# Staging of attention outputs for the first query chunk in idle SBUF regions, and filler order of chunk 5

A Trainium2 kernel in raw Bass for eight cores, reviewed for correctness before it was run.

## The reference

~~~python
import numpy as np
import jax
import jax.numpy as jnp
def _softmax(x, axis=-1):
    return jax.nn.softmax(x, axis=axis)
def _gelu(x):
    return jax.nn.gelu(x, approximate=True)
def _silu(x):
    return jax.nn.silu(x)
def _sigmoid(x):
    return jax.nn.sigmoid(x)
def _layernorm(x, axis=-1, eps=1e-5):
    m = jnp.mean(x, axis=axis, keepdims=True)
    v = jnp.var(x, axis=axis, keepdims=True)
    return (x - m) / jnp.sqrt(v + eps)
def _scatter_add(tgt, idx, src, axis=0):
    return tgt.at[idx].add(src)
def _segment_sum(src, seg, n):
    return jax.ops.segment_sum(src, seg, n)
kernel_name = 'mk_seq_postln_d1_jaxref_1024_d42590'
def setup_inputs(seed: int = 0):
    np.random.seed(seed)
    _w = jnp.asarray
    def _L0_attn_setup():
        import jax, jax.numpy as jnp
        import numpy as np
        NUM_HEADS = 16
        NEG = -1000000000.0
        def _split_heads(t, h):
            *lead, s, hd = t.shape
            return jnp.swapaxes(t.reshape(*lead, s, h, hd // h), -3, -2)
        key = jax.random.key(seed)
        ks = jax.random.split(key, 5)
        B, S, D = (4, 2048, 1024)
        scale = 1.0 / np.sqrt(D)
        return {'x': jax.random.normal(ks[0], (B, S, D), dtype=jnp.float32), 'WQ': jax.random.normal(ks[1], (D, D), dtype=jnp.float32) * scale, 'WK': jax.random.normal(ks[2], (D, D), dtype=jnp.float32) * scale, 'WV': jax.random.normal(ks[3], (D, D), dtype=jnp.float32) * scale, 'WO': jax.random.normal(ks[4], (D, D), dtype=jnp.float32) * scale}
    _L0_attn_in = _L0_attn_setup()
    def _L0_ffn_setup():
        import jax, jax.numpy as jnp
        import numpy as np
        EPS_RMS = 1e-06
        EPS_ACT = 1e-05
        def simple_rms_norm(x):
            ms = jnp.mean(jnp.square(x), axis=-1, keepdims=True)
            return x * jax.lax.rsqrt(ms + EPS_RMS)
        def activation_quant(x):
            absmax = jnp.max(jnp.abs(jax.lax.stop_gradient(x)), axis=-1, keepdims=True)
            scale = 127.0 / jnp.clip(absmax, EPS_ACT, None)
            q = jnp.clip(jnp.round(x * scale), -128.0, 127.0) / scale
            return x + jax.lax.stop_gradient(q - x)
        key = jax.random.key(seed)
        k1, k2, k3 = jax.random.split(key, 3)
        B, S, D_IN, D_OUT = (8, 8192, 1024, 1024)
        x = jax.random.normal(k1, (B, S, D_IN), dtype=jnp.float32)
        w_int8 = jax.random.randint(k2, (D_OUT, D_IN), -128, 128, dtype=jnp.int32)
        weight_scale = jnp.float32(127.0 / 0.06)
        bias = jax.random.normal(k3, (D_OUT,), dtype=jnp.float32) * 0.01
        return {'x': x, 'w_int8': w_int8, 'weight_scale': weight_scale, 'bias': bias}
    _L0_ffn_in = _L0_ffn_setup()
    _d = {
        "L0_attn_x": _L0_attn_in["x"],
        "L0_attn_WQ": _L0_attn_in["WQ"],
        "L0_attn_WK": _L0_attn_in["WK"],
        "L0_attn_WV": _L0_attn_in["WV"],
        "L0_attn_WO": _L0_attn_in["WO"],
        "L0_ffn_w_int8": _L0_ffn_in["w_int8"],
        "L0_ffn_weight_scale": _L0_ffn_in["weight_scale"],
        "L0_ffn_bias": _L0_ffn_in["bias"],
    }
    _x0 = _d["L0_attn_x"]
    _d["L0_attn_x"] = jax.random.normal(jax.random.fold_in(jax.random.key(seed), 1), (16, 2048, 1024), dtype=_x0.dtype)
    del _x0
    return _d
def reference(L0_attn_x, L0_attn_WQ, L0_attn_WK, L0_attn_WV, L0_attn_WO, L0_ffn_w_int8, L0_ffn_weight_scale, L0_ffn_bias):
    def _L0_attn_ref(x, WQ, WK, WV, WO):
        import jax, jax.numpy as jnp
        import numpy as np
        NUM_HEADS = 16
        NEG = -1000000000.0
        def _split_heads(t, h):
            *lead, s, hd = t.shape
            return jnp.swapaxes(t.reshape(*lead, s, h, hd // h), -3, -2)
        h = NUM_HEADS
        S = x.shape[-2]
        Q = _split_heads(x @ WQ.T, h)
        K = _split_heads(x @ WK.T, h)
        V = _split_heads(x @ WV.T, h)
        dk = Q.shape[-1]
        scores = jnp.einsum('bhqd,bhkd->bhqk', Q, K) / jnp.sqrt(jnp.float32(dk))
        causal = jnp.tril(jnp.ones((S, S), dtype=bool))
        scores = jnp.where(causal, scores, NEG)
        m = jnp.max(scores, axis=-1, keepdims=True)
        e = jnp.exp(scores - m)
        attn = e / jnp.sum(e, axis=-1, keepdims=True)
        out = jnp.einsum('bhqk,bhkd->bhqd', attn, V)
        out = jnp.swapaxes(out, -3, -2).reshape(*x.shape[:-1], -1)
        return out @ WO.T
    def _L0_ffn_ref(x, w_int8, weight_scale, bias):
        import jax, jax.numpy as jnp
        import numpy as np
        EPS_RMS = 1e-06
        EPS_ACT = 1e-05
        def simple_rms_norm(x):
            ms = jnp.mean(jnp.square(x), axis=-1, keepdims=True)
            return x * jax.lax.rsqrt(ms + EPS_RMS)
        def activation_quant(x):
            absmax = jnp.max(jnp.abs(jax.lax.stop_gradient(x)), axis=-1, keepdims=True)
            scale = 127.0 / jnp.clip(absmax, EPS_ACT, None)
            q = jnp.clip(jnp.round(x * scale), -128.0, 127.0) / scale
            return x + jax.lax.stop_gradient(q - x)
        w_deq = w_int8.astype(jnp.float32) * (1.0 / weight_scale) * weight_scale ** 0 * weight_scale
        w_deq = w_int8.astype(jnp.float32) * weight_scale
        x_norm = simple_rms_norm(x)
        x_q = activation_quant(x_norm)
        return jnp.einsum('bsd,od->bso', x_q, w_deq) + bias
    x = L0_attn_x
    x = _layernorm(x + _L0_attn_ref(x, L0_attn_WQ, L0_attn_WK, L0_attn_WV, L0_attn_WO), axis=-1)
    x = _layernorm(x + _L0_ffn_ref(x, L0_ffn_w_int8, L0_ffn_weight_scale, L0_ffn_bias), axis=-1)
    return x
~~~

## The kernel before

This version passed the check below.

Parts that the change does not touch are left out, as marked.

~~~python
import numpy as np
from contextlib import ExitStack
import concourse.bass as bass
import concourse.mybir as mybir
from concourse.bass_utils import run_bass_kernel_spmd
F32 = mybir.dt.float32
F16 = mybir.dt.float16
BF16 = mybir.dt.bfloat16
I32 = mybir.dt.int32
AF = mybir.ActivationFunctionType
ALU = mybir.AluOpType
AX = mybir.AxisListType
NCORE = 8
BPC = 2
S = 2048
D = 1024
EXP_SHIFT = -15.0
RNE = 1536.0
NCH = 8
NZ = 4
VS = 66
BASE = 16512
SIZES = (("wq", 16384), ("wk", 16384), ("wv", 16384), ("wo", 16384),
         ("w8", 16384), ("kt", 32768), ("vx", 33792), ("xt", 8192),
         ("qo", 16384), ("pt", 8192), ("os", 2048), ("z", 4096 * NZ),
         ("q16", 2048), ("qt8", 4096), ("bias", 4096), ("mask", 256),
         ("iot", 512), ("sm", 1024))
OFF = {}
_o = BASE
for _n, _s in SIZES:
    OFF[_n] = _o
    _o += _s
assert _o <= 229344, _o
class Filler:
    def __init__(self, name, ns, ready, pieces, done):
        self.name = name
        self.ns = ns
        self.ready = ready
        self.pieces = pieces
        self.done = done
def build_nc():
    nc = bass.Bass("TRN2", target_bir_lowering=False)
    x_h = nc.dram_tensor("x", [BPC, S, D], F32, kind="ExternalInput")
    xt_h = nc.dram_tensor("xt", [BPC, D, S], F32, kind="ExternalInput")
    wq_h = nc.dram_tensor("wqt", [D, D], F32, kind="ExternalInput")
    wk_h = nc.dram_tensor("wkt", [D, D], F32, kind="ExternalInput")
    wv_h = nc.dram_tensor("wvt", [D, D], F32, kind="ExternalInput")
    wo_h = nc.dram_tensor("wot", [D, D], F32, kind="ExternalInput")
    w8_h = nc.dram_tensor("w8t", [D, D], I32, kind="ExternalInput")
    ws_h = nc.dram_tensor("wsc", [1, 1], F32, kind="ExternalInput")
    bias_h = nc.dram_tensor("bias", [1, D], F32, kind="ExternalInput")
    y_h = nc.dram_tensor("y", [BPC, S, D], F32, kind="ExternalOutput")
    with ExitStack() as ctx:
        e = ctx.enter_context
        def at(name, shape, dtype, key, skip=0):
            return nc.alloc_sbuf_tensor_at(name, shape, dtype,
                                           offset=OFF[key] + skip)
        WQ = at("WQ", [128, 8192], BF16, "wq")
        WK = at("WK", [128, 8192], BF16, "wk")
        WV = at("WV", [128, 8192], BF16, "wv")
        WO = at("WO", [128, 8192], BF16, "wo")
        W8 = at("W8", [128, 8192], BF16, "w8")
        KT = at("KT", [128, 16384], BF16, "kt")
        VX = at("VX", [128, 16 * 16 * VS], BF16, "vx")
        XT0 = at("XT0", [128, 4096], BF16, "vx", 12 * 16 * VS * 2)
        XT1 = at("XT1", [128, 4096], BF16, "xt")
        QO = at("QO", [128, 8192], BF16, "qo")
        PT = at("PT", [128, 4096], BF16, "pt")
        OS = at("OS", [128, 1024], BF16, "os")
        Z = at("Z", [128, NZ * 1024], F32, "z")
        Q16 = at("Q16", [128, 1024], F16, "q16")
        QB = at("QB", [128, 1024], BF16, "q16")
        QT8 = at("QT8", [128, 2048], BF16, "qt8")
        BIAS = at("BIAS", [128, 1024], F32, "bias")
        MASK = at("MASK", [128, 128], BF16, "mask")
        IOT = at("IOT", [128, 128], I32, "iot")
        SM = at("SM", [128, 256], F32, "sm")
        EB = SM[:, 160:161]
        WS127 = SM[:, 161:162]
        WSB = SM[:, 162:163]
        NHALF = SM[:, 164:166]
        RINV = SM[:, 168:184]
        ps = e(nc.psum_tensor("ps", [128, 4096], F32))
        sem = {k: e(nc.semaphore("sem_" + k)) for k in
               ("t", "v", "s", "m", "x0a", "x0b", "xt", "xv", "wo", "w8", "cb", "bi")}
        for j in range(4):
            sem["wk%d" % j] = e(nc.semaphore("sem_wk%d" % j))
            sem["wq%d" % j] = e(nc.semaphore("sem_wq%d" % j))
        for j in range(2):
            sem["wv%d" % j] = e(nc.semaphore("sem_wv%d" % j))
            sem["ot%d" % j] = e(nc.semaphore("sem_ot%d" % j))
        sem["tr"] = e(nc.semaphore("sem_tr"))
        for j in range(NZ):
            sem["xl%d" % j] = e(nc.semaphore("sem_xl%d" % j))
            sem["ys%d" % j] = e(nc.semaphore("sem_ys%d" % j))
        block = e(nc.Block())
        ops = {k: [] for k in ("t", "v", "s", "g", "y")}
        count = {k: 0 for k in sem}
        known = {k: {} for k in ops}
        def emit(engine, fn):
            ops[engine].append(fn)
        def bump(key, n=1):
            count[key] += n
            return (key, count[key])
        def wait(engine, *toks):
            for key, val in toks:
                if known[engine].get(key, 0) >= val:
                    continue
                known[engine][key] = val
                emit(engine, lambda eng, s=sem[key], val=val:
                     eng.wait_ge(s, val))
        def ap(t, off, *dims):
            return bass.AP(t, off, [list(d) for d in dims])
        def wslice(w_h, W, c0, c1, key):
            def f(eng):
                src = ap(w_h, c0, (D, 128), (128 * D, 8), (1, c1 - c0))
                dst = ap(W, c0, (8192, 128), (1024, 8), (1, c1 - c0))
                eng.dma_start(dst, src).then_inc(sem[key], 16)
            emit("g", f)
            return bump(key, 16)
        def xt_load(dst_t, g, k0, k1, key):
            b, qc = g // 4, g % 4
            def f(eng):
                src = ap(xt_h, b * D * S + k0 * 128 * S + qc * 512,
                         (S, 128), (128 * S, k1 - k0), (1, 512))
                dst = ap(dst_t, k0 * 512, (4096, 128), (512, k1 - k0),
                         (1, 512))
                eng.dma_start(dst, src).then_inc(sem[key], 16)
            emit("g", f)
            return bump(key, 16)
        tok_xt = {}
        tok_w = {}
        x0a = xt_load(XT0, 0, 0, 4, "x0a")
        tok_w["k", 0] = wslice(wk_h, WK, 0, 256, "wk0")
        x0b = xt_load(XT0, 0, 4, 8, "x0b")
        tok_w["q", 0] = wslice(wq_h, WQ, 0, 256, "wq0")
        tok_xt[0] = (x0a, x0b)
        for j in range(1, 4):
            tok_w["k", j] = wslice(wk_h, WK, 256 * j, 256 * j + 256,
                                   "wk%d" % j)
            tok_w["q", j] = wslice(wq_h, WQ, 256 * j, 256 * j + 256,
                                   "wq%d" % j)
        for j in range(2):
            tok_w["v", j] = wslice(wv_h, WV, 512 * j, 512 * j + 512,
                                   "wv%d" % j)
        tok_xt[1] = (xt_load(XT1, 1, 0, 8, "xt"),)
        tok_w["o"] = wslice(wo_h, WO, 0, 1024, "wo")
        tok_w["8"] = wslice(w8_h, W8, 0, 1024, "w8")
        def f(eng):
            eng.iota(IOT[:, :], [[1, 128]],
                     channel_multiplier=-1).then_inc(sem["m"], 1)
        emit("g", f)
        tok_iota = bump("m")
        def f(eng):
            eng.dma_start(WSB, ap(ws_h, 0, (0, 128), (1, 1))
                          ).then_inc(sem["cb"], 16)
        emit("y", f)
        tok_cb = bump("cb", 16)
        def f(eng):
            eng.memset(EB, EXP_SHIFT)
            eng.memset(NHALF, -0.5)
            eng.memset(ap(VX, 64, (256 * VS, 128), (VS, 12 * 16), (1, 1)),
                       1.0).then_inc(sem["v"], 1)
        emit("v", f)
        tok_const = bump("v")
        wait("v", tok_cb, tok_iota)
        def f(eng):
            eng.tensor_single_scalar(MASK[:, :], IOT[:, :], 0.0, ALU.is_ge)
            eng.tensor_scalar(WS127, WSB, 1.0 / 127.0, None,
                              ALU.mult).then_inc(sem["v"], 1)
        consts_fn = f
        ops["v"], vhead = [], ops["v"]
        st = {"now": 0.0, "debt": 0.0, "evac": 0, "open": None, "dve": 0.0,
# ... lines 174 to 178 left out
        def spend(ns):
            st["now"] += ns
            while True:
# ... lines 182 to 186 left out
                x[2]()
            while (bg and st["now"] >= st["hold"]
                   and (st["dve"] <= st["now"] or len(bg) > 12)):
                cost, fn = bg.pop(0)
                dve_load(cost)
# ... lines 192 to 204 left out
        def open_bank(fl):
            n = min((0, 1), key=lambda k: bank_time[k])
            wait("t", *bank_free[n])
            return [fl, n, list(fl.pieces(n))]
# ... lines 209 to 240 left out
        def force(name):
            if st["open"] is not None and st["open"][0].name == name:
                while st["open"] is not None:
                    step()
# ... lines 245 to 271 left out
        def evac_engine(g):
# ... lines 273 to 275 left out
            if g < 0:
                return "s" if i % 2 else "v"
            if qc == 0:
                return "s"
            if qc == 1:
                return "s" if i % 2 else "v"
            return "v"
        def copy_out(engine, dst, src, key):
            if engine == "s":
                emit("s", lambda eng: eng.copy(dst, src).then_inc(
                    sem["s"], 1))
            else:
                dve_load(750.0)
                emit("v", lambda eng: eng.tensor_copy(dst, src).then_inc(
# ... lines 290 to 294 left out
        def xt_of(g):
            return XT0 if g in in_v else XT1
        def proj_filler(which, g, i):
            W = WQ if which == "q" else WK
            X = xt_of(g)
# ... lines 300 to 306 left out
            def done(n):
                en = evac_engine(state["g"])
                if which == "q":
                    sl = (g * 8 + i) % 16
                    dst = QO[:, sl * 512:sl * 512 + 512]
                else:
                    c0 = i * 2048 + (g % 4) * 512
                    dst = KT[:, c0:c0 + 512]
                wait(en, t_tok())
                tok = copy_out(en, dst, bank_of(n), en)
                (tok_q if which == "q" else tok_k)[g, i] = tok
                proj_left[g] -= 1
                if proj_left[g] == 0:
# ... lines 320 to 322 left out
            def ready():
                if g not in tok_xt:
                    return False
                if which == "q" and g >= 2:
                    return wo_left.get(g - 2, 8) == 0
                if which == "k" and g == 4:
                    return state["s_done"].get(3, -1) >= i
                return True
            return Filler((which, g, i), 1728.0, ready, pieces, done)
        def v_filler(g, r, dc):
            X = xt_of(g)
# ... lines 334 to 341 left out
            def done(n):
                en = evac_engine(state["g"])
                row = (g % 4) * 4 + r
                dst = ap(VX, row * 16 * VS + dc * 8 * VS, (256 * VS, 128),
                         (VS, 8), (1, 64))
                src = ap(ps, 3072 + n * 512, (4096, 128), (64, 8),
                         (1, 64))
                wait(en, t_tok())
# ... lines 350 to 364 left out
        def next_xt(g, t):
            if g in (2, 5):
                wait("v", t)
                emit("v", lambda eng: eng.memset(
                    ap(VX, 12 * 16 * VS + 64, (256 * VS, 128),
                       (VS, 4 * 16), (1, 1)), 1.0).then_inc(sem["v"], 1))
                tok_ones[g // 4] = bump("v")
            nxt = {0: 2, 1: 3, 3: 4, 4: 6, 6: 7}.get(g)
            if nxt is not None:
                wait("g", t)
                tok_xt[nxt] = (xt_load(xt_of(nxt), nxt, 0, 8,
                                       "xv" if nxt in in_v else "xt"),)
        tok_ones = {}
        def xt5_load(t):
# ... lines 379 to 382 left out
        units = []
        for su, (g, q0, nq) in enumerate(subs):
            first_k = 4 * (g % 4) + q0
            for hp in range(8):
                if nq == 4:
                    kinds = ["d0", "d1", "d2"] + list(range(first_k))
                else:
                    kinds = ["e"] + list(range(0, first_k, 2))
                for kd in kinds:
# ... lines 392 to 394 left out
        def s_matmuls(u):
            su, hp, kd = units[u]
            g, q0, nq = subs[su]
            k0 = 4 * (g % 4) + q0
            if nq == 2:
                if kd == "e":
                    return [(k0, 0, q0 * 128, 256),
# ... lines 402 to 410 left out
        def emit_s(u):
# ... lines 412 to 421 left out
            if u >= 2:
                wait("t", tok_exp[u - 2])
            else:
                wait("t", tok_const)
            sl = (g * 8 + hp) % 16
# ... lines 427 to 450 left out
            if kd in ("d2", "e"):
                c0, nc_ = (256, 256) if kd == "d2" else (0, 384)
                dst = ap(PT, pt0 + c0, (4096, 128), (512, 2), (1, nc_))
                src = ap(ps, s0 + c0, (4096, 128), (512, 2), (1, nc_))
            else:
                dst = PT[:, pt0:pt0 + 1024]
                src = ps[:, s0:s0 + 1024]
            emit("s", lambda eng: eng.activation(
                dst, src, AF.Exp, bias=EB, scale=0.125
            ).then_inc(sem["s"], 1))
            tok_exp[u] = bump("s")
            cols = sum(n for _, _, _, n in mm)
            exp_end[u] = (max(exp_end.get(u - 1, 0.0), st["now"] + 600.0)
                          + 60.0 + 1.97 * cols)
            if kd in ("d0", "d1", "d2", "e"):
                wait("g", tok_exp[u], tok_consts2[0])
                m0, step_, nb = {"d0": (0, 128, 1), "d1": (0, 128, 2),
                                 "d2": (256, 128, 1), "e": (0, 256, 2)}[kd]
                blk = ap(PT, pt0 + m0, (4096, 128), (512, 2), (step_, nb),
                         (1, 128))
                msk = ap(MASK, 0, (128, 128), (0, 2), (0, nb), (1, 128))
                emit("g", lambda eng: eng.tensor_tensor(
                    blk, blk, msk, ALU.mult).then_inc(sem["m"], 1))
                tok_mask[u] = bump("m")
            spend(100.0 + 216.0)
        def pv_lists(u):
            su, hp, kd = units[u]
            g, q0, nq = subs[su]
            k0 = 4 * (g % 4) + q0
            if kd == "e":
                return [(k0, 1, 128)], [(k0, 0, 0), (k0 + 1, 1, 256)]
            if nq == 2:
                return [(kd + j, q, j * 256 + q * 128)
                        for j in range(2) for q in range(2)], []
            if kd == "d0":
                return [(k0, q, q * 128) for q in (1, 2, 3)], [(k0, 0, 0)]
            if kd == "d1":
                return ([(k0 + 1, 2, 256), (k0 + 1, 3, 384)],
                        [(k0 + 1, 1, 128), (k0 + 3, 3, 0)])
            if kd == "d2":
                return [(k0 + 2, 3, 384)], [(k0 + 2, 2, 256)]
            return [(kd, q, q * 128) for q in range(4)], []
        pv_count = {}
        exp_end = {}
        def o_place(su, hp):
            nq = subs[su][2]
            if nq == 4:
                return 2048, 512, False
            return 2048 + ((su * 8 + hp) % 2) * 512, nq * 65, True
        def emit_pv(u, items, last_of_unit):
            su, hp, kd = units[u]
            g, q0, nq = subs[su]
            b = g // 4
            if not items:
                return
            n0 = pv_count.get((su, hp), 0)
            pv_count[su, hp] = n0 + len(items)
            first_k = 4 * (g % 4) + q0
            total = first_k * nq + nq * (nq + 1) // 2
            i = su * 8 + hp
            if n0 == 0 and i:
                back = 2 if nq < 4 and subs[(i - 2) // 8][2] < 4 else 1
                wait("t", tok_oe[(i - back) // 8, (i - back) % 8])
            o_at, o_head, one = o_place(su, hp)
            wait("t", tok_exp[u])
            for k, _, _ in items:
                key = (b * 4 + k // 4, k % 4, hp // 4)
                force(("v",) + key)
                wait("t", tok_v[key])
                if k >= 12:
                    wait("t", tok_ones[b])
            pt0 = (u % 4) * 1024
            items = list(items)
            def f(eng):
                for j, (k, q, c0) in enumerate(items):
                    for s_ in range(2):
                        h = hp * 2 + s_
                        last = eng.matmul(
                            ps[:, o_at + s_ * o_head + q * 65:
                               o_at + s_ * o_head + q * 65 + 65],
                            PT[:, pt0 + s_ * 512 + c0:
                               pt0 + s_ * 512 + c0 + 128],
                            VX[:, (k * 16 + h) * VS:(k * 16 + h) * VS + 65],
                            start=(n0 + j == 0 and not (one and s_)),
                            stop=(n0 + j == total - 1
                                  and not (one and not s_)),
                            skip_group_check=True)
                last.then_inc(sem["t"], 1)
            emit("t", f)
            tok = bump("t")
            if last_of_unit:
                tok_pv[u] = tok
            if pv_count[su, hp] == total:
                st["hold"] = 0.0
                o_out(su, hp)
            elif total - pv_count[su, hp] <= 4:
                st["hold"] = st["now"] + 2000.0
            spend(60.0 * len(items))
        def o_out(su, hp):
            g, q0, nq = subs[su]
            i = su * 8 + hp
            state["o_done"][su] = hp
            if (g, hp) == (3, 7):
                pv_end = t_tok()
                later(2000.0, lambda: xt5_load(pv_end))
            wait("v", t_tok())
            if i >= 2:
                wait("v", tok_ot[(i - 2) // 8, (i - 2) % 8])
            o0 = (i % 2) * 512
            r0 = 168 + (i % 2) * 8
            o_at, o_head, _ = o_place(su, hp)
            def f(eng):
                eng.reciprocal(ap(SM, r0, (256, 128), (4, 2), (1, nq)),
                               ap(ps, o_at + 64, (4096, 128), (o_head, 2),
                                  (65, nq)))
                eng.drain()
                eng.tensor_tensor(
                    ap(OS, o0, (1024, 128), (64, 2), (128, nq), (1, 64)),
                    ap(ps, o_at, (4096, 128), (o_head, 2), (65, nq), (1, 64)),
                    ap(SM, r0, (256, 128), (4, 2), (1, nq), (0, 64)),
                    ALU.mult).then_inc(sem["v"], 1)
            emit("v", f)
            dve_load(1100.0)
            tok_oe[su, hp] = bump("v")
            wait("y", tok_oe[su, hp])
            c0 = ((g * 8 + hp) % 16) * 512 + q0 * 128
            key = "ot%d" % (i % 2)
            emit("y", lambda eng: eng.dma_start_transpose(
                ap(QO, c0, (8192, 128), (128, nq), (1, 128)),
                OS[:, o0:o0 + nq * 128]).then_inc(sem[key], 16))
            tok_ot[su, hp] = bump(key, 16)
            if hp == 7:
                later(5500.0, lambda: state["ot_all"].add(su))
        tok_x, tok_store, tok_sm, tok_q16, tok_qt8 = {}, {}, {}, {}, {}
        tok_sm2, tok_out = {}, {}
        tflag = {"qt8": set(), "resid": set()}
        wo_left = {}
        def zt(n, c0=0, c1=1024):
            z0 = (n % NZ) * 1024
            return Z[:, z0 + c0:z0 + c1]
        def sm(n, c0, c1):
            s0 = (n % 4) * 40
            return SM[:, s0 + c0:s0 + c1]
        def rows(t_h, n):
            g, r = n // 4, n % 4
            return ap(t_h, (g // 4) * S * D + ((g % 4) * 512 + r * 128) * D,
                      (D, 128), (1, D))
        def x_load(n):
            if n >= 4 * NCH:
                return
            if n >= NZ:
                wait("y", tok_store[n - NZ])
            key = "xl%d" % (n % NZ)
            emit("y", lambda eng: eng.dma_start(
                zt(n), rows(x_h, n)).then_inc(sem[key], 16))
            tok_x[n] = bump(key, 16)
        def wo_filler(n, dc):
            g, r = n // 4, n % 4
            su = g if g < NCH - 1 else g + r // 2
            def pieces(m):
                return eight(
                    m,
                    lambda kk: QO[:, ((g * 8 + kk) % 16) * 512 + r * 128:
                                  ((g * 8 + kk) % 16) * 512 + r * 128 + 128],
                    lambda kk: WO[:, kk * 1024 + dc * 512:
                                  kk * 1024 + dc * 512 + 512],
                    lambda: (tok_w["o"],) + tuple(tok_ot[su, h]
                                                  for h in range(8)))
            def done(m):
                wo_left[g] = wo_left.get(g, 8) - 1
                wait("v", t_tok(), tok_x[n])
                dve_load(750.0)
                z = zt(n, dc * 512, dc * 512 + 512)
                emit("v", lambda eng: eng.scalar_tensor_tensor(
                    z, bank_of(m), 1.0, z, ALU.mult, ALU.add
                ).then_inc(sem["v"], 1))
                tok = bump("v")
                if dc == 1:
                    z_stats(n)
                return tok
            return Filler(("wo", n, dc), 1728.0,
                          lambda: su in state["ot_all"] and n in tok_x,
                          pieces, done)
        def z_stats(n):
            def col(j):
                return sm(n, j, j + 1)
            def part(j):
                z = zt(n, j * 512, j * 512 + 512)
                def stats(eng):
                    if j == 0:
                        eng.drain()
                    eng.bn_stats(sm(n, 16 + 6 * j, 22 + 6 * j), z)
                def high(eng):
                    eng.tensor_reduce(col(2 + j), z, AX.X, ALU.max)
                def low(eng):
                    eng.tensor_reduce(col(4 + j), z, AX.X, ALU.min)
                for f in (stats, high, low):
                    bg.append((750.0, lambda f=f: emit("v", f)))
            part(0)
            part(1)
            def f(eng):
                eng.drain()
                eng.bn_aggr(sm(n, 0, 2), sm(n, 16, 28))
                eng.tensor_tensor(col(2), col(2), col(3), ALU.max)
                eng.tensor_tensor(col(4), col(4), col(5), ALU.min)
                eng.drain()
                eng.tensor_scalar(col(30), col(1), 1e-5, None, ALU.add)
                eng.tensor_scalar(col(31), col(1), 1.0 + 1e-6, 1e-11,
                                  ALU.mult, ALU.add)
                eng.tensor_scalar(col(12), col(0), -1.0, None, ALU.mult)
                eng.tensor_scalar(col(8), col(2), col(0), None,
                                  ALU.subtract)
                eng.tensor_scalar(col(4), col(4), col(0), -1.0,
                                  ALU.subtract, ALU.mult)
                eng.drain()
                eng.tensor_tensor(col(9), col(8), col(4),
                                  ALU.max).then_inc(sem["v"], 1)
            def go():
                emit("v", f)
                wait("g", bump("v"))
                emit("g", lambda eng: eng.tensor_tensor(
                    sm(n, 6, 8), sm(n, 30, 32), NHALF, ALU.pow).then_inc(
                        sem["m"], 1))
                tok = bump("m")
                later(1500.0, lambda: bg.insert(0, (1200.0,
                                                    lambda: scales(n, tok))))
            bg.append((1400.0, go))
        def scales(n, tok):
            def col(j):
                return sm(n, j, j + 1)
# ... lines 681 to 696 left out
        def quant(n):
            if n and n - 1 not in tok_qt8:
                later(300.0, lambda: quant(n))
                return
# ... lines 701 to 726 left out
        def turn(n, tok):
            if n >= 2 and n - 2 not in tok_ffn:
                later(300.0, lambda: turn(n, tok))
                return
# ... lines 731 to 734 left out
            emit("y", lambda eng: eng.dma_start_transpose(
                ap(QT8, t0, (2048, 128), (128, 8), (1, 128)),
                QB[:, :]).then_inc(sem["tr"], 16))
            tok_qt8[n] = bump("tr", 16)
            later(4000.0, lambda: tflag["qt8"].add(n))
        tok_ffn = {}
        def ffn_filler(n, dc):
            def pieces(m):
                return eight(
                    m,
                    lambda kk: QT8[:, (n % 2) * 1024 + kk * 128:
                                   (n % 2) * 1024 + kk * 128 + 128],
                    lambda kk: W8[:, kk * 1024 + dc * 512:
# ... lines 748 to 766 left out
            return Filler(("ffn", n, dc), 1728.0,
                          lambda: n in tflag["qt8"] and n in tflag["resid"],
                          pieces, done)
        def y_stats(n):
            def part(j):
                def f(eng):
                    if j == 0:
                        eng.drain()
                    eng.bn_stats(sm(n, 16 + 6 * j, 22 + 6 * j),
                                 zt(n, j * 512, j * 512 + 512))
                bg.append((750.0, lambda: emit("v", f)))
            part(0)
            part(1)
            def f(eng):
                eng.drain()
                eng.bn_aggr(sm(n, 28, 30), sm(n, 16, 28))
                eng.drain()
                eng.tensor_scalar(sm(n, 30, 31), sm(n, 29, 30), 1e-5, None,
                                  ALU.add).then_inc(sem["v"], 1)
            def go():
                emit("v", f)
                on_act = state["g"] % 4 <= 1
                wait("g", bump("v"))
                def power(eng):
                    i = eng.tensor_tensor(sm(n, 31, 32), sm(n, 30, 31),
                                          SM[:, 164:165], ALU.pow)
                    if on_act:
                        eng.drain()
                        i = eng.tensor_scalar(
                            sm(n, 32, 33), sm(n, 28, 29), sm(n, 31, 32),
                            -1.0, ALU.mult, ALU.mult)
                    i.then_inc(sem["m"], 1)
                emit("g", power)
                tok_sm2[n] = bump("m")
                later(1800.0, lambda: out(n, on_act))
            bg.append((700.0, go))
        def out(n, on_act):
            if on_act:
                wait("s", tok_sm2[n])
                emit("s", lambda eng: eng.activation(
                    zt(n), zt(n), AF.Identity, bias=sm(n, 32, 33),
                    scale=sm(n, 31, 32)).then_inc(sem["s"], 1))
                store(n, bump("s"))
            else:
                def go():
                    wait("v", tok_sm2[n])
                    emit("v", lambda eng: eng.tensor_scalar(
                        zt(n), zt(n), sm(n, 28, 29), sm(n, 31, 32),
                        ALU.subtract, ALU.mult).then_inc(sem["v"], 1))
                    store(n, bump("v"))
                bg.append((900.0, go))
        def store(n, tok):
            wait("y", tok)
            key = "ys%d" % (n % NZ)
            emit("y", lambda eng: eng.dma_start(
                rows(y_h, n), zt(n)).then_inc(sem[key], 16))
            tok_store[n] = bump(key, 16)
            later(4000.0, lambda: x_load(n + NZ))
        state["s_done"], state["o_done"] = {}, {}
        state["ot_all"] = set()
        tok_consts2 = [None]
        ops["v"] = vhead
        emit("v", consts_fn)
        tok_consts2[0] = bump("v")
        for i in range(8):
            main.append(proj_filler("k", 0, i))
            main.append(proj_filler("q", 0, i))
        for dc in range(2):
            for r in range(4):
                main.append(v_filler(0, r, dc))
        while main or st["open"]:
            step()
        wait("y", t_tok())
        for n in range(NZ):
            x_load(n)
        emit("y", lambda eng: eng.dma_start(
            BIAS[:, :], ap(bias_h, 0, (0, 128), (1, 1024))
        ).then_inc(sem["bi"], 16))
        tok_bias = bump("bi", 16)
        def chunk_list(g):
            P = [4 * (g - 1) + r for r in range(4)]
            wo = [[wo_filler(n, dc) for dc in range(2)] for n in P] \
                if g else [[]] * 4
            ff = [[ffn_filler(n, dc) for dc in range(2)] for n in P] \
                if g else [[]] * 4
            if g + 1 < NCH:
                k = [[proj_filler("k", g + 1, i)] for i in range(8)]
                q = [[proj_filler("q", g + 1, i)] for i in range(8)]
                v = [[v_filler(g + 1, r, dc)] for dc in range(2)
                     for r in range(4)]
            else:
                k = q = v = [[]] * 8
            late = []
            if g == 3:
                order = [wo[0], wo[1], k[0], ff[0], wo[2], k[1],
                         ff[1], wo[3], k[2], q[0], ff[2],
                         q[1], k[3], q[2], ff[3], v[0], v[1], q[3],
                         v[2], v[3]]
                late = [v[4], v[5], v[6], v[7], k[4], q[4], k[5], q[5],
                        k[6], q[6], k[7], q[7]]
            else:
                order = [wo[0], wo[1], k[0], k[1], k[2], k[3], ff[0],
                         wo[2], k[4], k[5], ff[1], k[6], wo[3], k[7],
                         v[0], ff[2], v[1], v[2], v[3], ff[3],
                         v[4], v[5], v[6], v[7], q[0], q[1], q[2], q[3]]
                late = [q[4], q[5], q[6], q[7]]
                if g == 2:
                    order, late = order + late, []
            return sum(order, []), sum(late, [])
        def behind(tiles):
            fl = [wo_filler(n, dc) for n in tiles for dc in range(2)]
            fl += [ffn_filler(n, dc) for n in tiles for dc in range(2)]
            return fl
        carry = []
        pairs = {}
        for p in range(len(units) // 2):
            pairs.setdefault(subs[units[2 * p][0]][0], []).append(p)
        npair = len(units) // 2
        def pv_pair(p, gap, between=None):
            if p < 0:
                gap()
                if between is not None:
                    between()
                gap()
                return
            c, d = 2 * p, 2 * p + 1
            cu, cm = pv_lists(c)
            du, dm = pv_lists(d)
            emit_pv(c, cu, not cm)
            if units[c][:2] != units[d][:2]:
                if cm:
                    wait("t", tok_mask[c])
                    emit_pv(c, cm, True)
                gap()
                if between is not None:
                    between()
                emit_pv(d, du, not dm)
            else:
                gap()
                if between is not None:
                    between()
                emit_pv(d, du, not dm)
                if cm:
                    wait("t", tok_mask[c])
                    emit_pv(c, cm, True)
            if dm:
                wait("t", tok_mask[d])
                emit_pv(d, dm, True)
            gap()
        for g in range(NCH):
            state["g"] = g
            mine, late = chunk_list(g)
            if g == NCH - 1:
                mine += behind([4 * g, 4 * g + 1])
            main.extend(carry)
            main.extend(mine)
            carry = late
            todo = 2 * len(pairs[g])
            gaps = [todo]
            def gap():
                fill(left() / max(1, gaps[0]))
                gaps[0] -= 1
            for p in pairs[g]:
                emit_s(2 * p)
                if g % 4 == 3:
                    pv_pair(p - 1, gap, lambda p=p: emit_s(2 * p + 1))
                else:
                    emit_s(2 * p + 1)
                    pv_pair(p - 1, gap)
        state["g"] = NCH
        def gap():
            fill(1728.0)
        pv_pair(npair - 1, gap)
        main.extend(behind([4 * NCH - 2, 4 * NCH - 1]))
        while main or st["open"] or timed or bg:
            if step() == 0.0:
                spend(100.0)
        for n in range(4 * NCH - NZ, 4 * NCH):
            wait("y", tok_store[n])
        @block.tensor
        def _(eng):
            for fn in ops["t"]:
                fn(eng)
        @block.vector
        def _(eng):
            for fn in ops["v"]:
                fn(eng)
        @block.scalar
        def _(eng):
            for fn in ops["s"]:
                fn(eng)
        @block.gpsimd
        def _(eng):
            for fn in ops["g"]:
                fn(eng)
        @block.sync
        def _(eng):
            for fn in ops["y"]:
                fn(eng)
    return nc
_NC_CACHE = None
def kernel(L0_attn_x, L0_attn_WQ, L0_attn_WK, L0_attn_WV, L0_attn_WO,
           L0_ffn_w_int8, L0_ffn_weight_scale, L0_ffn_bias):
    global _NC_CACHE
    x = np.ascontiguousarray(np.asarray(L0_attn_x, dtype=np.float32))
    xt = np.ascontiguousarray(np.swapaxes(x, 1, 2))
    wqt = np.ascontiguousarray(np.asarray(L0_attn_WQ, np.float32).T)
# ... lines 974 to 979 left out
    if _NC_CACHE is None:
        _NC_CACHE = build_nc()
# ... lines 982 to 994 left out
~~~

## The change

During the first query chunk the quantisation buffers at `q16` and `qt8` are idle. The change gives each of that chunk's eight head pairs its own 512-column staging slot (two in `OS`, two in `O6`, four in `QT8`). VectorE then no longer waits for the transpose of two head pairs earlier before normalising the next one. Separately, chunk 5 now finishes all projections of chunk 6 inside itself, as chunk 2 already does for chunk 3, so the last input slab can load earlier.

~~~diff
--- before.py
+++ after.py
@@ -69,8 +69,9 @@
         OS = at("OS", [128, 1024], BF16, "os")
         Z = at("Z", [128, NZ * 1024], F32, "z")
         Q16 = at("Q16", [128, 1024], F16, "q16")
         QB = at("QB", [128, 1024], BF16, "q16")
+        O6 = at("O6", [128, 1024], BF16, "q16")
         QT8 = at("QT8", [128, 2048], BF16, "qt8")
         BIAS = at("BIAS", [128, 1024], F32, "bias")
         MASK = at("MASK", [128, 128], BF16, "mask")
         IOT = at("IOT", [128, 128], I32, "iot")
@@ -553,20 +554,23 @@
             if (g, hp) == (3, 7):
                 pv_end = t_tok()
                 later(2000.0, lambda: xt5_load(pv_end))
             wait("v", t_tok())
-            if i >= 2:
+            if su:
                 wait("v", tok_ot[(i - 2) // 8, (i - 2) % 8])
-            o0 = (i % 2) * 512
+            out, o_row, o0 = OS, 1024, (i % 2) * 512
+            if su == 0 and i >= 2:
+                out, o_row, o0 = ((O6, 1024, (i - 2) * 512) if i < 4 else
+                                  (QT8, 2048, (i - 4) * 512))
             r0 = 168 + (i % 2) * 8
             o_at, o_head, _ = o_place(su, hp)
             def f(eng):
                 eng.reciprocal(ap(SM, r0, (256, 128), (4, 2), (1, nq)),
                                ap(ps, o_at + 64, (4096, 128), (o_head, 2),
                                   (65, nq)))
                 eng.drain()
                 eng.tensor_tensor(
-                    ap(OS, o0, (1024, 128), (64, 2), (128, nq), (1, 64)),
+                    ap(out, o0, (o_row, 128), (64, 2), (128, nq), (1, 64)),
                     ap(ps, o_at, (4096, 128), (o_head, 2), (65, nq), (1, 64)),
                     ap(SM, r0, (256, 128), (4, 2), (1, nq), (0, 64)),
                     ALU.mult).then_inc(sem["v"], 1)
             emit("v", f)
@@ -576,9 +580,9 @@
             c0 = ((g * 8 + hp) % 16) * 512 + q0 * 128
             key = "ot%d" % (i % 2)
             emit("y", lambda eng: eng.dma_start_transpose(
                 ap(QO, c0, (8192, 128), (128, nq), (1, 128)),
-                OS[:, o0:o0 + nq * 128]).then_inc(sem[key], 16))
+                out[:, o0:o0 + nq * 128]).then_inc(sem[key], 16))
             tok_ot[su, hp] = bump(key, 16)
             if hp == 7:
                 later(5500.0, lambda: state["ot_all"].add(su))
         tok_x, tok_store, tok_sm, tok_q16, tok_qt8 = {}, {}, {}, {}, {}
@@ -869,9 +873,9 @@
                          wo[2], k[4], k[5], ff[1], k[6], wo[3], k[7],
                          v[0], ff[2], v[1], v[2], v[3], ff[3],
                          v[4], v[5], v[6], v[7], q[0], q[1], q[2], q[3]]
                 late = [q[4], q[5], q[6], q[7]]
-                if g == 2:
+                if g in (2, 5):
                     order, late = order + late, []
             return sum(order, []), sum(late, [])
         def behind(tiles):
             fl = [wo_filler(n, dc) for n in tiles for dc in range(2)]
~~~

## The check

The check is the build for the chip, then a run in the instruction-level simulator with its race detector on. The run must end, and the outputs must be finite and agree with the reference within bounds. The ways it can end:

A. it passes
B. a data race: two accesses to the same memory (SBUF, PSUM or DRAM) that nothing orders, a PSUM bank conflict among them
C. a semaphore race: a wait that different increments can meet, or an increment or clear that is not ordered with a wait and can change what the wait sees
D. deadlock or hang: instructions wait on each other for ever, whether the build finds the cycle, the simulator stops, or the run times out
E. NaN or inf turns up in an output or on the way
F. wrong values: finite, but they differ from the reference by more than the check allows
G. a read of memory that was never written or still holds another tile's data, or an access out of bounds
H. the build refuses the kernel: no space, an operand or instruction that the hardware rules do not allow, or a check of the builder such as low-precision accumulation
I. the chip stops the program with an error

## The review, before the run

**Staging slots, su 0.** Slot use is i=0,1 in `OS` at 0 and 512, i=2,3 in `O6` at 0 and 512, and i=4..7 in `QT8` at 0, 512, 1024 and 1536. Row strides 1024 and 2048 match the tensors, and `nq` is 4, so each slot is exactly 512 wide. No slot is reused within su 0, so dropping the wait creates no write-after-read there.

**Return to OS.** i=8 waits `tok_ot[0, 6]`, which is `ot0 >= 64`. i=9 waits `ot1 >= 64`. Four transposes of 16 make exactly 64 on each semaphore, and no later one can yet have been issued. These waits need every increment, so they are sound.

**O6 against Q16/QB, and QT8 against the quantised transposes.** The first `quant(0)` depends on `wo_filler(0, dc)`. Its matmuls come after TensorE waits for all eight `tok_ot[0, h]`, ending at 64 on both semaphores. The chain then runs t, v, g, v, s, v, y. The overwrites are ordered after the staging reads.

**PSUM and RINV.** `o_at` is protected by `wait("t", tok_oe[...])` with `back` = 1. `wait("v", t_tok())` then also orders the reuse of `r0` behind the previous normalisation. Removing the transpose wait does not weaken this.

**Names.** `out` in `o_out` is local and is captured per call. It does not disturb the later function `out(n, on_act)`.

**Transposes in flight.** All are issued from the sync queue, so there is one crossbar stream.

**Chunk 5 order.** `q(6, i)` writes QO slot i, last used by chunk 4. Readiness requires `wo_left.get(g - 2, 8) == 0`, and the evacuation waits `t_tok()`. Chunk 5 uses slots 8..15. The slab for chunk 7 still loads only after the last projection of chunk 6. This looks safe.

**Semaphores ot0 and ot1: least trusted.** The key is still `"ot%d" % (i % 2)`. Before, `wait("v", tok_ot[i-2])` ran before normalisation i. The sync engine waits `tok_oe[i]` before issuing transpose i, so transpose i-2 had landed before i could increment the same semaphore. Each semaphore had at most one DMA in flight, and its increments formed a chain.

Now `if su:` skips that wait for all of su 0. Transposes 0, 2, 4 and 6 can all be in flight on `ot0`, and 1, 3, 5 and 7 on `ot1`. Their `tok_oe` waits order only the issue, not the completions. The Trainium skill's DMA page says completion is not FIFO within an issuing engine, and that two in-flight DMAs sharing a semaphore can fill each other's counts.

The consumer waits at intermediate values. `wo_filler` passes `tuple(tok_ot[su, h] for h in range(8))`, and `wait` emits them in that order: `ot0 >= 16`, `ot1 >= 16`, `ot0 >= 32`, up to 64. `known` skips only values already reached, so 16, 32 and 48 are really emitted on TensorE. `ot0 >= 16` can be met by transpose 0, by transpose 2, or by a mixture.

TensorE probably has no earlier ordering that would excuse this. The fillers become ready 5500 ns after `o_out(0, 7)`, roughly two unit pairs later by the schedule's own costs. VectorE's `ot0 >= 64` wait comes at the end of head pair (1, 0), about three and a half pairs later, and reaches TensorE only through `tok_oe[1, 0]`.

The data itself should be right, since the waits for 64 are also emitted before the matmuls read QO. The objection is to the semaphore protocol. Elsewhere the visible code keeps one in-flight DMA per semaphore (`wk0..3`, `x0a`/`x0b`, `xl%d`, `ys%d`). The change breaks that pattern without adding semaphores. It passes only if the detector treats transposes on one queue as completing in order.

Chances: A 27%, B 6%, C 60%, D 2%, E 1%, F 1%, G 2%, H 1%, I 0%.

Forecast: C

## The result

The version failed with a semaphore race.

~~~text
SemaphoreRace: PE (I-833) waits for semaphore $121 sem_ot0 >= 16, which can be met by SP (I-13916) (incremented it to 16) and also by SP (I-13928) (incremented it to 64): on hardware the wait may pass after either.
~~~

## The repair

A later version passed the same check. Against the failing version:

~~~diff
--- before.py
+++ after.py
@@ -83,18 +83,19 @@
         RINV = SM[:, 168:184]
         ps = e(nc.psum_tensor("ps", [128, 4096], F32))
         sem = {k: e(nc.semaphore("sem_" + k)) for k in
                ("t", "v", "s", "m", "x0a", "x0b", "xt", "xv", "wo", "w8", "cb", "bi")}
         for j in range(4):
             sem["wk%d" % j] = e(nc.semaphore("sem_wk%d" % j))
             sem["wq%d" % j] = e(nc.semaphore("sem_wq%d" % j))
         for j in range(2):
             sem["wv%d" % j] = e(nc.semaphore("sem_wv%d" % j))
+        for j in range(8):
             sem["ot%d" % j] = e(nc.semaphore("sem_ot%d" % j))
         sem["tr"] = e(nc.semaphore("sem_tr"))
         for j in range(NZ):
             sem["xl%d" % j] = e(nc.semaphore("sem_xl%d" % j))
             sem["ys%d" % j] = e(nc.semaphore("sem_ys%d" % j))
         block = e(nc.Block())
         ops = {k: [] for k in ("t", "v", "s", "g", "y")}
         count = {k: 0 for k in sem}
         known = {k: {} for k in ops}
@@ -572,19 +573,19 @@
                     ap(out, o0, (o_row, 128), (64, 2), (128, nq), (1, 64)),
                     ap(ps, o_at, (4096, 128), (o_head, 2), (65, nq), (1, 64)),
                     ap(SM, r0, (256, 128), (4, 2), (1, nq), (0, 64)),
                     ALU.mult).then_inc(sem["v"], 1)
             emit("v", f)
             dve_load(1100.0)
             tok_oe[su, hp] = bump("v")
             wait("y", tok_oe[su, hp])
             c0 = ((g * 8 + hp) % 16) * 512 + q0 * 128
-            key = "ot%d" % (i % 2)
+            key = "ot%d" % (i % 2 if i >= 8 else i)
             emit("y", lambda eng: eng.dma_start_transpose(
                 ap(QO, c0, (8192, 128), (128, nq), (1, 128)),
                 out[:, o0:o0 + nq * 128]).then_inc(sem[key], 16))
             tok_ot[su, hp] = bump(key, 16)
             if hp == 7:
                 later(5500.0, lambda: state["ot_all"].add(su))
         tok_x, tok_store, tok_sm, tok_q16, tok_qt8 = {}, {}, {}, {}, {}
         tok_sm2, tok_out = {}, {}
         tflag = {"qt8": set(), "resid": set()}
~~~

## Which parts matter

Each of these was run through the same check:

- only the part of the repair at lines 92 to 92 (from `sem["ot%d" % j] = e(nc.semaphore("sem_ot%d" % j))`) of the failing version: failed with a semaphore race, as before

## Why

**The lines.** The change replaced `if i >= 2:` by `if su:` in front of `wait("v", tok_ot[(i - 2) // 8, (i - 2) % 8])`. It kept `key = "ot%d" % (i % 2)`. In su 0, the head pairs i = 0, 2, 4 and 6 all transpose on `sem_ot0`, and i = 1, 3, 5 and 7 on `sem_ot1`.

**What the wait had done.** Before the change, VectorE waited for transpose i-2 before it normalised head pair i. The sync engine waits for `tok_oe[su, hp]` before it issues transpose i. So i-2 had landed before i was issued, and the increments of each semaphore formed a chain. The wait protected the staging slot and, unsaid, this chain as well.

**How the message arises.** With a private slot per head pair the slot needs no wait in su 0. The wait goes, and the chain goes with it. `tok_oe` now orders only the issue of the transposes.

On `sem_ot0`, `bump(key, 16)` hands out 16, 32, 48 and 64 for i = 0, 2, 4 and 6. `wo_filler` names all eight tokens of the chunk, and TensorE (PE in the message) waits for `sem_ot0 >= 16` among them. The message names the increments to 16 and to 64, which by this count belong to i = 0 and i = 6. The numbers I-13916 and I-13928 differ by 12, which agrees with six trips of one wait and one transpose on the sync engine. If transpose 6 lands first, its 16 alone meets a wait meant for transpose 0.

**The repair.** `key = "ot%d" % (i % 2 if i >= 8 else i)` gives each transpose of su 0 its own semaphore, and `for j in range(8):` creates the six that were missing. During su 0 each semaphore then receives a single increment of 16, so `>= 16` has one meaning.

The declaration alone was run and failed with a semaphore race, as before, so the key line is what removes the fault. The key line alone is not run. As the code reads, `bump` would find no `count["ot2"]` and the build would stop, so the two belong together. This cures the ambiguity in su 0: no wait line was removed, and the early overlap stays. The wait of i = 8 does change: `sem_ot0 >= 64` had needed all four transposes of `sem_ot0`, and `sem_ot6 >= 16` needs transpose 6 alone.

**Unrelated lines.** The slots in `O6` and `QT8` and the chunk 5 order `if g in (2, 5):` remain in the version that passed.

**Not settled.** In the repaired version i = 8 makes VectorE wait for transpose 6 on `sem_ot6`. Yet it rewrites the `OS` slot of transpose 0, and its transpose bumps `sem_ot0` again. What orders these behind transpose 0 may come through TensorE, if its `wo_filler` waits stand before the last matmul of that head pair. The scheduler lines that decide this are left out. The check reported no race there in this schedule.

## On a chip

The ambiguous wait is real on a chip: the Trainium skill's page "DMA: Bandwidth & Descriptors" says that completion is not FIFO within an issuing engine and that two DMAs in flight on one semaphore can fill each other's count. Wrong data is unlikely here, because the tuple in `wo_filler` also holds the tokens for 64 on both semaphores, and 64 needs all four transposes of each. That rests on the printed tuple and on `eight`, whose body is left out, and it was not run on a chip.

## The review in hindsight

The review forecast C and named both the semaphore and the very wait of the message. The deciding step was to ask what the dropped wait had done besides guarding the slot. It wrote that "Each semaphore had at most one DMA in flight, and its increments formed a chain", and then set the emitted value `ot0 >= 16` against four transposes that could all be in flight.

It also separated the data hazard, which the waits for 64 probably cover, from the protocol fault that the check reports. One loose end is the statement that "the waits for 64 are also emitted before the matmuls read QO". That depends on `eight`, whose body is left out, so it should have been marked as likely. The emission of the wait for 16 rests on `eight` too, and the message confirms that one.

## What to carry to other kernels

When a wait is removed because its buffer is no longer shared, ask what else the wait was ordering. A wait on an earlier DMA may also be all that keeps two DMAs on one semaphore from being in flight together. Count the DMAs that can then be in flight per semaphore, and look for consumers that wait on intermediate multiples of 16. Give each such DMA its own semaphore, and change the key that selects it; declaring more semaphores without using them left this race in place. Then check each later reuse of a slot or a semaphore again: a wait for the shared total had covered every DMA on it, and a wait on one private semaphore counts only one DMA's increment.
